# Rescheduling of the first-half combine, a separate load of the second half's shared-expert rows, and router scatters issued per block

A Trainium2 kernel in raw Bass for eight cores, reviewed for correctness before it was run.

## The reference

~~~python
import numpy as np
import jax
import jax.numpy as jnp
def _softmax(x, axis=-1):
    return jax.nn.softmax(x, axis=axis)
def _gelu(x):
    return jax.nn.gelu(x, approximate=True)
def _silu(x):
    return jax.nn.silu(x)
def _sigmoid(x):
    return jax.nn.sigmoid(x)
def _layernorm(x, axis=-1, eps=1e-5):
    m = jnp.mean(x, axis=axis, keepdims=True)
    v = jnp.var(x, axis=axis, keepdims=True)
    return (x - m) / jnp.sqrt(v + eps)
def _scatter_add(tgt, idx, src, axis=0):
    return tgt.at[idx].add(src)
def _segment_sum(src, seg, n):
    return jax.ops.segment_sum(src, seg, n)
kernel_name = 'mk_sandwich_d1_jaxref_1024_5518d8'
def setup_inputs(seed: int = 0):
    np.random.seed(seed)
    _w = jnp.asarray
    def _L0_attn_setup():
        import jax, jax.numpy as jnp
        from jax import lax
        import numpy as np
        D_MODEL = 1024
        D_STATE = 16
        D_CONV = 4
        EXPAND = 2
        D_INNER = EXPAND * D_MODEL
        B, L = (2, 2048)
        key = jax.random.key(seed)
        ks = jax.random.split(key, 8)
        s = 0.02
        x = jax.random.normal(ks[0], (B, L, D_MODEL), dtype=jnp.float32)
        in_proj_w = jax.random.normal(ks[1], (D_MODEL, 2 * D_INNER), dtype=jnp.float32) * s
        conv_w = jax.random.normal(ks[2], (D_INNER, 1, D_CONV), dtype=jnp.float32) * 0.2
        conv_b = jax.random.normal(ks[3], (D_INNER,), dtype=jnp.float32) * 0.02
        x_proj_w = jax.random.normal(ks[4], (D_INNER, 2 * D_STATE + 1), dtype=jnp.float32) * s
        dt_w = jax.random.normal(ks[5], (D_INNER,), dtype=jnp.float32) * 0.1
        dt_b = jnp.full((D_INNER,), -2.0, dtype=jnp.float32)
        A_log = jnp.log(jnp.broadcast_to(jnp.arange(1, D_STATE + 1, dtype=jnp.float32), (D_INNER, D_STATE)))
        Dp = jnp.ones((D_INNER,), dtype=jnp.float32)
        out_proj_w = jax.random.normal(ks[6], (D_INNER, D_MODEL), dtype=jnp.float32) * s
        return {'x': x, 'in_proj_w': in_proj_w, 'conv_w': conv_w, 'conv_b': conv_b, 'x_proj_w': x_proj_w, 'dt_w': dt_w, 'dt_b': dt_b, 'A_log': A_log, 'D': Dp, 'out_proj_w': out_proj_w}
    _L0_attn_in = _L0_attn_setup()
    def _L0_ffn_setup():
        import jax, jax.numpy as jnp
        import numpy as np
        B, L, D = (2, 2048, 1024)
        E = 15
        H = D * 1
        K = 3
        T = 1.0
        key = jax.random.key(seed)
        ks = jax.random.split(key, 12)
        s = 0.02
        return {'x': jax.random.normal(ks[0], (B, L, D), dtype=jnp.float32), 'router_W': jax.random.normal(ks[1], (D, E), dtype=jnp.float32) * s, 'router_b': jnp.zeros((E,), dtype=jnp.float32), 'sW1': jax.random.normal(ks[2], (D, H), dtype=jnp.float32) * s, 'sb1': jnp.zeros((H,), dtype=jnp.float32), 'sW2': jax.random.normal(ks[3], (H, D), dtype=jnp.float32) * s, 'sb2': jnp.zeros((D,), dtype=jnp.float32), 'eW1': jax.random.normal(ks[4], (E, D, H), dtype=jnp.float32) * s, 'eb1': jnp.zeros((E, H), dtype=jnp.float32), 'eW2': jax.random.normal(ks[5], (E, H, D), dtype=jnp.float32) * s, 'eb2': jnp.zeros((E, D), dtype=jnp.float32)}
    _L0_ffn_in = _L0_ffn_setup()
    _d = {
        "L0_attn_x": _L0_attn_in["x"],
        "L0_attn_in_proj_w": _L0_attn_in["in_proj_w"],
        "L0_attn_conv_w": _L0_attn_in["conv_w"],
        "L0_attn_conv_b": _L0_attn_in["conv_b"],
        "L0_attn_x_proj_w": _L0_attn_in["x_proj_w"],
        "L0_attn_dt_w": _L0_attn_in["dt_w"],
        "L0_attn_dt_b": _L0_attn_in["dt_b"],
        "L0_attn_A_log": _L0_attn_in["A_log"],
        "L0_attn_D": _L0_attn_in["D"],
        "L0_attn_out_proj_w": _L0_attn_in["out_proj_w"],
        "L0_ffn_router_W": _L0_ffn_in["router_W"],
        "L0_ffn_router_b": _L0_ffn_in["router_b"],
        "L0_ffn_sW1": _L0_ffn_in["sW1"],
        "L0_ffn_sb1": _L0_ffn_in["sb1"],
        "L0_ffn_sW2": _L0_ffn_in["sW2"],
        "L0_ffn_sb2": _L0_ffn_in["sb2"],
        "L0_ffn_eW1": _L0_ffn_in["eW1"],
        "L0_ffn_eb1": _L0_ffn_in["eb1"],
        "L0_ffn_eW2": _L0_ffn_in["eW2"],
        "L0_ffn_eb2": _L0_ffn_in["eb2"],
    }
    _x0 = _d["L0_attn_x"]
    _d["L0_attn_x"] = jax.random.normal(jax.random.fold_in(jax.random.key(seed), 1), (8, 2048, 1024), dtype=_x0.dtype)
    del _x0
    return _d
def reference(L0_attn_x, L0_attn_in_proj_w, L0_attn_conv_w, L0_attn_conv_b, L0_attn_x_proj_w, L0_attn_dt_w, L0_attn_dt_b, L0_attn_A_log, L0_attn_D, L0_attn_out_proj_w, L0_ffn_router_W, L0_ffn_router_b, L0_ffn_sW1, L0_ffn_sb1, L0_ffn_sW2, L0_ffn_sb2, L0_ffn_eW1, L0_ffn_eb1, L0_ffn_eW2, L0_ffn_eb2):
    def _L0_attn_ref(x, in_proj_w, conv_w, conv_b, x_proj_w, dt_w, dt_b, A_log, D, out_proj_w):
        import jax, jax.numpy as jnp
        from jax import lax
        import numpy as np
        D_MODEL = 1024
        D_STATE = 16
        D_CONV = 4
        EXPAND = 2
        D_INNER = EXPAND * D_MODEL
        B, L = (2, 2048)
        b, l, _ = x.shape
        d_inner, d_state = A_log.shape
        d_conv = conv_w.shape[-1]
        xz = jnp.einsum('bld,de->ble', x, in_proj_w)
        x_, z = jnp.split(xz, 2, axis=-1)
        xc = jnp.transpose(x_, (0, 2, 1))
        xc = lax.conv_general_dilated(xc, conv_w, window_strides=(1,), padding=[(d_conv - 1, 0)], feature_group_count=d_inner, dimension_numbers=('NCH', 'OIH', 'NCH'))
        xc = xc + conv_b[None, :, None]
        x_ = jax.nn.silu(jnp.transpose(xc, (0, 2, 1)))
        bcd = jnp.einsum('ble,ep->blp', x_, x_proj_w)
        Bm = bcd[..., :d_state]
        C = bcd[..., d_state:2 * d_state]
        dt = jax.nn.softplus(bcd[..., -1:] * dt_w + dt_b)
        A = -jnp.exp(A_log)
        dA = jnp.exp(dt[..., None] * A)
        dBx = (dt * x_)[..., None] * Bm[:, :, None, :]
        def step(h, inp):
            dA_t, dBx_t, C_t = inp
            h = dA_t * h + dBx_t
            y_t = jnp.einsum('bdn,bn->bd', h, C_t)
            return (h, y_t)
        h0 = jnp.zeros((b, d_inner, d_state), dtype=x.dtype)
        xs = (jnp.swapaxes(dA, 0, 1), jnp.swapaxes(dBx, 0, 1), jnp.swapaxes(C, 0, 1))
        _, ys = lax.scan(step, h0, xs)
        y = jnp.swapaxes(ys, 0, 1) + x_ * D
        y = y * jax.nn.silu(z)
        return jnp.einsum('ble,ed->bld', y, out_proj_w)
    def _L0_ffn_ref(x, router_W, router_b, sW1, sb1, sW2, sb2, eW1, eb1, eW2, eb2):
        import jax, jax.numpy as jnp
        import numpy as np
        B, L, D = (2, 2048, 1024)
        E = 15
        H = D * 1
        K = 3
        T = 1.0
        b, l, d = x.shape
        n = b * l
        xt = x.reshape(n, d)
        shared = jax.nn.relu(xt @ sW1 + sb1) @ sW2 + sb2
        logits = xt @ router_W + router_b
        probs = jax.nn.softmax(logits / T, axis=-1)
        top_p, top_i = jax.lax.top_k(probs, K)
        cw = jnp.zeros((n, E), dtype=probs.dtype)
        cw = cw.at[jnp.arange(n)[:, None], top_i].set(top_p)
        h = jax.nn.relu(jnp.einsum('nd,edh->neh', xt, eW1) + eb1)
        ye = jnp.einsum('neh,ehd->ned', h, eW2) + eb2
        routed = jnp.einsum('ned,ne->nd', ye, cw)
        return (shared + routed).reshape(b, l, d)
    x = L0_attn_x
    x = x + _layernorm(_L0_attn_ref(_layernorm(x, axis=-1), L0_attn_in_proj_w, L0_attn_conv_w, L0_attn_conv_b, L0_attn_x_proj_w, L0_attn_dt_w, L0_attn_dt_b, L0_attn_A_log, L0_attn_D, L0_attn_out_proj_w), axis=-1)
    x = x + _layernorm(_L0_ffn_ref(_layernorm(x, axis=-1), L0_ffn_router_W, L0_ffn_router_b, L0_ffn_sW1, L0_ffn_sb1, L0_ffn_sW2, L0_ffn_sb2, L0_ffn_eW1, L0_ffn_eb1, L0_ffn_eW2, L0_ffn_eb2), axis=-1)
    return x
~~~

## The kernel before

This version passed the check below.

Parts that the change does not touch are left out, as marked.

~~~python
import contextlib
import numpy as np
import concourse.bass as bass
import concourse.mybir as mybir
from concourse.bass_utils import run_bass_kernel_spmd
F32 = mybir.dt.float32
F16 = mybir.dt.float16
BF16 = mybir.dt.bfloat16
I32 = mybir.dt.int32
U32 = mybir.dt.uint32
AL = mybir.AluOpType
ACT = mybir.ActivationFunctionType
AX = mybir.AxisListType
D = 1024
DI = 2048
L = 2048
NS = 16
NE = 15
NG = 16
T = 512
NQ = L // T
NB = L // 128
EPS = 1e-5
XR = 20
HB = 8
NSU = 4
NU = NSU + NE
CAP = 256
NRT = 2 * NE
SHARED = NE * CAP
LAST = 256
KC = {}
NCW = 0
# ... lines 34 to 37 left out
NFW = 728 + 3 * NRT + 6 * HB
# ... lines 39 to 45 left out
class Unit:
    def __init__(self, half, expert, part, buf, lead):
        self.half, self.expert, self.part, self.buf, self.lead = half, expert, part, buf, lead
        self.routed = expert < NE
# ... lines 50 to 87 left out
UNITS, PIECES = make_units()
# ... lines 89 to 95 left out
    return before(i) < 0 or UNITS[before(i)].expert != UNITS[i].expert
def shared(n):
    return [i for i, u in enumerate(UNITS) if not u.routed and 4 * u.half + u.part == n][0]
def routed_before(i):
    return max([k for k in range(i) if UNITS[k].routed], default=-1)
def early(i):
    return UNITS[i].at[("w1", 0)] < LAST
S14 = shared(6)
E0 = [i for i, u in enumerate(UNITS) if u.half == 1 and u.routed][0]
def comb_steps():
    out = {}
    for b in range(8):
        out[(0, b)] = (LAST + 5 if b == 0 else UNITS[S14].at[("w2", 1, 1)] if b == 1
                       else UNITS[E0].at[("mT", 0)] - 8 + b)
        out[(1, b)] = END1 + 5 + b
    return out
def make_plan():
    p = Plan()
    for tb in range(4):
        p.put(p.act, -1, "norm1", 0, tb)
        p.put(p.pe, -1, "lnT", 0, tb)
        p.put(p.act, -1, "ev_lnT", 0, tb)
    p.put(p.dve, -1, "diags")
    p.put(p.act, -1, "consts")
    for g in range(NG + 1):
        if g < NG:
# ... lines 122 to 134 left out
    for q in range(NQ + 1):
# ... lines 136 to 191 left out
                p.put(p.pe, o + 58 + g, "zin", q + 1, g)
                p.put(p.act, o + 59 + g, "ev_zin", q + 1, g)
            p.put(p.act, o + 62, "siluz", q + 1, 0)
        if q >= 1:
            f = UNITS[shared(2 * q - 2)]
            a = f.at[("w1", 3)] + 5 if q < NQ else f.at[("w1", 0)] + 9
            p.put(p.dve, a, "r_max", q - 1)
            p.put(p.act, a + 1, "r_exp", q - 1)
            p.put(p.dve, a + 2, "r_top", q - 1)
            p.put(p.pe, a + 3, "rank", q - 1)
            p.put(p.act, a + 4, "ev_rank", q - 1)
            p.put(p.dve, a + 5, "r_slot", q - 1)
            p.put(p.pool, a + 5 + (q < NQ), "scatter", q - 1)
    for h in range(2):
        n = LAST - 26 if h == 0 else UNITS[E0].at[("w2", 0, 0)]
        p.put(p.pe, n, "cwT", h)
        p.put(p.act, n + 1, "ev_cwT", h)
    for step, t in PIECES:
        p.put(p.pe, step, *t)
        p.put(p.act, step + 1, *{"mT": ("ev_mT",), "w1": ("relu",), "w2": ("ev_w2",)}[t[0]], *t[1:])
    for i, u in enumerate(UNITS):
        if u.routed:
            for a in range(2):
                soon = UNITS[i - 1].at[("mT", a)] if u.lead and UNITS[i - 1].routed else u.at[("mT", a)] - 5
                p.put(p.pool, soon, "gather", i, a)
    for i, u in enumerate(UNITS):
        for rw in range(2):
            p.put(p.pool, u.at[("w2", 1, rw)] + 1, "y", i, rw)
    for i, u in enumerate(UNITS):
        if loads(i) and early(i):
            k = before(i)
            for m in range(2):
                for piece in range(2):
                    at = 64 + 9 if k < 0 else UNITS[k].at[("w1", 2 * piece + 1) if m == 0 else ("w2", piece, 1)] + 1
                    p.put(p.pool, at, "load", i, m, piece)
    for (h, b), s in comb_steps().items():
        p.put(p.pe, s, "comb", h, b)
        first = (h, b) == (0, 0)
        p.put(p.dve, s + 1, "st4", h, b)
        p.put(p.act, s + 1 + first, "norm4", h, b)
        p.put(p.dve, s + 3, "fin", h, b)
    return p
F_KINDS = ("lnT", "xin", "conv", "zin", "xproj", "op", "x3T", "cwT")
T_KINDS = ("logit", "rank", "mT")
class Order:
    def __init__(self, plan):
        self.f, self.t = {}, {}
        self.step = {}
        self.units = []
        self.unit_of = {}
        self.unit_end = {}
        for step in sorted(plan.pe):
# ... lines 244 to 276 left out
def build_program():
# ... lines 278 to 281 left out
    def din(name, shape, dt=F32):
        return nc.dram_tensor(name, list(shape), dt, kind="ExternalInput").ap()
    def dscr(name, shape, dt):
        return nc.dram_tensor(name, list(shape), dt, kind="Internal").ap()
# ... lines 286 to 297 left out
    out_t = nc.dram_tensor("out", [L, D], F32, kind="ExternalOutput").ap()
# ... lines 299 to 310 left out
    with st:
        def sb(name, shape, dt=F32):
            return st.enter_context(nc.sbuf_tensor(name, list(shape), dt))
        def sem(name):
            return st.enter_context(nc.semaphore(name))
# ... lines 316 to 404 left out
        FB = [st.enter_context(nc.psum_tensor("ps_f%d" % i, [128, 512], F32)) for i in range(2)]
        YB = st.enter_context(nc.psum_tensor("ps_y", [128, 512], F32))
        TBK = st.enter_context(nc.psum_tensor("ps_t", [128, 512], F32))
        AB = [st.enter_context(nc.psum_tensor("ps_a%d" % i, [128, 512], F32)) for i in range(2)]
        CB = [st.enter_context(nc.psum_tensor("ps_c%d" % i, [128, 512], F32)) for i in range(2)]
# ... lines 410 to 435 left out
        block = st.enter_context(nc.Block())
        def wbuf(buf, m, piece):
            w = ((wa[:, 0, :], wa[:, 1, :]), (w_late[:, 0, :], w_late[:, 1, :]), (w_xr, w_wr), (w_zr, w_ab))[buf][m]
            return w[:, piece * 4096:(piece + 1) * 4096]
# ... lines 440 to 460 left out
        def xc(h, b):
            if h == 0:
                return (ds[:, 0:D], ds[:, D:2 * D], zr[:, 16:20, :].rearrange("p a n -> p (a n)").bitcast(F32),
                        xr[:, 16:20, :].rearrange("p a n -> p (a n)").bitcast(F32))[b % 4]
            return (w_zr, w_ab)[b // 4][:, 2048 * (b % 4):2048 * (b % 4 + 1)].bitcast(F32)
        def cg(h, b):
            if h == 0:
                if b % 4 >= 2:
                    return w_zr[:, (b % 4 - 2) * 4096:(b % 4 - 1) * 4096]
                return (av, bv)[b % 4].rearrange("p a n t -> p (a n t)")[:, 0:4096].bitcast(BF16)
            return (wa[:, 0, :], wa[:, 1, :], w_xr, w_wr)[b // 2][:, (b % 2) * 4096:(b % 2 + 1) * 4096]
        def banks(h, b):
            return ((CB, FB, AB) if h == 0 else (FB, CB, AB))[b % 3]
        def fbk(task):
            return FB[od.f[task] % 2]
        XT_IX = {key: n for n, key in enumerate(od.xt)}
        XL_IX = {key: n for n, key in enumerate(od.xl)}
        X3_VAL, X2_VAL = {}, {}
        count = [0, 0]
        for n, key in enumerate(od.xl):
            count[n % 2] += key[0] == "l2"
            X3_VAL[key] = 16 * count[n % 2]
        count = [0, 0]
        for n, key in enumerate(od.xt):
            count[n % 2] += key[0] == "l2"
# ... lines 486 to 499 left out
        def sp_prog(sy):
# ... lines 501 to 513 left out
            def load_unit(n):
# ... lines 515 to 519 left out
                if u[0] == "w":
                    if u[2] < 4:
                        sy.wait_ge(d_wxs, 64)
                    else:
                        first = od.unit_of[("w", 0, u[2])]
                        sy.wait_ge(d_ws[first % 2], 16 * (first // 2 + 1))
                    sy.dma_start(wr[:, n % 2, :], scr_in[u[2]]).then_inc(d_w[n % 2], 16)
                else:
# ... lines 528 to 540 left out
            def store_bc(q):
                sy.wait_ge(a_bc, q + 1)
                sy.dma_start(scr_dt[q:q + 1, :], bcd[32:33, :]).then_inc(d_bcs, 16)
                sy.wait_ge(a_fev, od.f[("xproj", q)] + 1)
                sy.dma_start(scr_bc[q], bch[:]).then_inc(d_bcs, 16)
                sy.wait_ge(d_bcs, 32 * (q + 1))
# ... lines 547 to 577 left out
            def load_e(i, m, piece):
                x, k = UNITS[i], before(i)
                if k >= 0:
                    if m == 0:
                        sy.wait_ge(p_w1, 4 * k + 2 + 2 * piece)
                    else:
                        sy.wait_ge(p_c, 4 * k + 2 + 2 * piece)
                    if x.buf == 0 and early(k):
                        sy.wait_ge(d_ep[2 * m + piece], 16 * LOAD_IX[k])
                elif x.buf == 1:
                    sy.wait_ge(v_hc, LAST)
                else:
                    sy.wait_ge(p_y, LAST)
                    sy.wait_ge(p_f, od.f[("op", NQ - 1, 1, 3)] + 1)
                    if x.buf == 3:
# ... lines 593 to 595 left out
                else:
                    sy.wait_ge(d_ce[0], 32)
                sy.dma_start(wbuf(x.buf, m, piece), scr_e[x.expert, m, piece]).then_inc(e_done(i, m, piece), 16)
            def store_cw(h):
                sy.wait_ge(v_cwf, 2 * h + 2)
                sy.dma_start(scr_cw[h], pr[:].rearrange("p b e -> p (b e)")).then_inc(d_cw, 16)
            def load_xc(h, b):
                for slot in range(2):
                    sy.wait_ge(d_x2s[slot], X2_VAL[last_of(od.xt, slot, 2 * h + 1)])
                if h == 0:
                    if b < 2:
                        sy.wait_ge(p_y, LAST)
                        sy.wait_ge(v_wdt, LAST // 4)
                    elif b < 4:
                        sy.wait_ge(p_y, LAST)
                        sy.wait_ge(p_f, od.f[("op", NQ - 1, 1, 3)] + 1)
                    else:
                        sy.wait_ge(d_xc[b - 4], 48)
                else:
                    last = max(i for i, u in enumerate(UNITS) if u.buf == 3)
                    if b < 4:
                        sy.wait_ge(p_w1, 4 * last + 2 * (b // 2) + 2)
                    else:
                        sy.wait_ge(p_c, 4 * last + 2 * (b // 2 - 2) + 2)
                blk = 8 * h + b
                sy.dma_start(xc(h, b), scr_x2[blk * 128:(blk + 1) * 128, :]).then_inc(d_xc[b], 16)
            def load_cg(h, b):
                if h == 0:
                    if b < 2:
                        sy.wait_ge(p_y, LAST)
                    elif b < 4:
                        sy.wait_ge(p_f, od.f[("op", NQ - 1, 1, 3)] + 1)
                    else:
                        sy.wait_ge(p_cb, b - 3)
                done = 1 + max(i for i, u in enumerate(UNITS) if u.half == h)
                for rw in range(2):
                    sy.wait_ge(d_ys[rw], 16 * done)
                if h == 1:
                    sy.wait_ge(p_c, 4 * done)
                sy.dma_start(cg(h, b), scr_y[h].rearrange("(t k) n -> t (k n)", k=4)[128 * b:128 * (b + 1), :]
                             ).then_inc(d_xc[b], 16)
            def store_out(h, b):
                blk = 8 * h + b
                sy.wait_ge(v_out, blk + 1)
                sy.dma_start(out_t[blk * 128:(blk + 1) * 128, :], xc(h, b)).then_inc(d_xc[b], 16)
            sy.dma_start(kc[:], pk_c).then_inc(d_c, 16)
            load_xt(0)
            load_xt(1)
            sy.dma_start(km[:], pk_m).then_inc(d_m, 16)
            for n in range(2, 4):
                sy.dma_start(xrow(n), x_in[n * 128:(n + 1) * 128, :]).then_inc(d_wo3[n - 2], 16)
            sy.dma_start(k_fst, pk_f).then_inc(d_f, 16)
# ... lines 648 to 664 left out
            for h in range(2):
                sy.dma_start(scr_si[h][0:NRT * 128, :].rearrange("(p n) c -> p (n c)", p=128), k_zero).then_inc(d_zi, 16)
            for n in range(2):
                sy.wait_ge(d_wf[n], 16)
                sy.dma_start(scr_in[od.units[n][2]], wr[:, n, :]).then_inc(d_ws[n], 16)
            n_unit = 2
            for step in range(0, plan.end):
# ... lines 672 to 727 left out
                        n_xt += 1
                    if tb < 2:
                        store_x3(NQ - 1, tb)
                for task in MOE_AT.get(step, []):
                    if task[0] == "load":
                        load_e(*task[1:])
                    elif task[0] == "x3":
                        store_x3(*task[1:])
                    elif task[0] == "cw":
                        store_cw(*task[1:])
                    elif task[0] == "xc":
                        load_xc(*task[1:])
                    elif task[0] == "cg":
                        load_cg(*task[1:])
                    elif task[0] == "out":
                        store_out(*task[1:])
            for b in range(8):
                sy.wait_ge(d_xc[b], 96)
            slow_sp(sy)
        def pool_prog(g):
            def load_first(n):
                if n >= 2:
                    g.wait_ge(p_f, od.f[od.unit_end[od.units[n - 2]]] + 1)
                    g.wait_ge(d_ws[n % 2], 16 * ((n - 2) // 2 + 1))
                g.dma_start(wr[:, n % 2, :], w_in[od.units[n][2]]).then_inc(d_wf[n % 2], 16)
            def gather(i, a):
                x = UNITS[i]
                k = routed_before(i)
                if k >= 0:
                    g.wait_ge(p_t, od.t[("mT", k, a)] + 1)
                g.wait_ge(v_x2, u_read(i))
                for slot in range(2):
                    g.wait_ge(d_x3s[slot], X3_VAL[last_of(od.xl, slot, 2 * x.half + 1)])
                g.indirect_dma_start(xg(a), None, scr_x3[x.half],
                                     bass.IndirectOffsetOnAxis(sinfo[:, x.half, 2 * x.expert + a, 0:1], 0)
                                     ).then_inc(d_xg[a], 16)
            def scatter(q):
                h, b0 = q // 2, 4 * (q % 2)
                if q == 0:
                    g.wait_ge(d_zi, 32)
                g.wait_ge(v_slot, q + 1)
                for b in range(b0, b0 + 4):
                    for k in range(3):
                        g.indirect_dma_start(scr_si[h], bass.IndirectOffsetOnAxis(sli[:, h, k, b:b + 1], 0),
                                             info[:, k, b, :], None).then_inc(d_sc, 16)
                if q % 2 == 1:
                    g.wait_ge(d_sc, 24 * 16 * (h + 1))
                    g.dma_start(sinfo[:, h], scr_si[h][0:NRT * 128, :].rearrange("(t p) c -> p t c", p=128)
                                ).then_inc(d_si, 16)
                    g.wait_ge(d_si, 16 * (h + 1))
            def load_e(i, m, piece):
                x, k = UNITS[i], before(i)
                if k >= 0:
                    if m == 0:
                        g.wait_ge(p_w1, 4 * k + 2 + 2 * piece)
                    else:
                        g.wait_ge(p_c, 4 * k + 2 + 2 * piece)
                if x.routed:
                    g.wait_ge(d_ce[1], 16 * 30)
                else:
                    g.wait_ge(d_ce[0], 32)
                g.dma_start(wbuf(x.buf, m, piece), scr_e[x.expert, m, piece]).then_inc(e_done(i, m, piece), 16)
            def store_y(i, rw):
                x = UNITS[i]
                g.wait_ge(a_cev, 4 * i + 2 + rw + 1)
                if x.routed:
                    g.indirect_dma_start(scr_y[x.half], bass.IndirectOffsetOnAxis(sinfo[:, x.half, 2 * x.expert + rw, 2:3], 0),
                                         ysc[:, rw, :], None, bounds_check=bound, oob_is_err=False
                                         ).then_inc(d_ys[rw], 16)
                else:
                    row = 256 * x.part + 128 * rw
                    g.dma_start(scr_y[x.half].rearrange("(t k) n -> t k n", k=4)[row:row + 128, 3, :],
                                ysc[:, rw, :]).then_inc(d_ys[rw], 16)
            bound = g.to_reg(4 * (L // 2) - 1)
            for mg in range(4):
# ... lines 803 to 810 left out
            for step in range(0, plan.end):
# ... lines 812 to 821 left out
                    src = (s_w1, s_w2)[wi] if e == 15 else (e_w1, e_w2)[wi][e]
                    g.wait_ge(v_hc, step)
                    g.dma_start(scr_e[e, wi], src).then_inc(d_ce[n_cast >= 2], 16)
                    n_cast += 1
                for task in plan.pool.get(step, []):
                    if task[0] == "gather":
                        gather(task[1], task[2])
                    elif task[0] == "load":
                        load_e(*task[1:])
                    elif task[0] == "y":
                        store_y(*task[1:])
                    elif task[0] == "scatter":
                        scatter(task[1])
        def dve_prog(v):
            cnt = [0]
            def chain(inst):
                inst.then_inc(v_chain, 1)
                cnt[0] += 1
                v.wait_ge(v_chain, cnt[0])
            def stats(src, mv, done):
                v.bn_stats(bst[:, 0, :], src[:, 0:512])
                chain(v.bn_stats(bst[:, 1, :], src[:, 512:1024]))
                chain(v.bn_aggr(mv[:, 0:2], bst[:]))
                v.tensor_scalar(mv[:, 2:3], mv[:, 0:1], -1.0, None, AL.mult).then_inc(done, 1)
            def st2(q, tb):
                v.wait_ge(a_fev, od.f[("op", q, 1, tb)] + 1)
                stats(usl(q, tb), mv2[:, tb, :], v_s2)
            def x2(q, tb):
# ... lines 850 to 867 left out
            def st4(h, b):
# ... lines 869 to 873 left out
                chain(v.bn_aggr(mv4[:, n % 2, 0:2], bst[:]))
                v.tensor_scalar(mv4[:, n % 2, 2:3], mv4[:, n % 2, 0:1], -1.0, None, AL.mult).then_inc(v_s4, 1)
            def fin(h, b):
                n = 8 * h + b
                v.wait_ge(a_n4, n + 1)
                for dh in range(2):
                    out = xc(h, b)[:, dh * 512:(dh + 1) * 512]
                    inst = v.scalar_tensor_tensor(out, banks(h, b)[dh][:], mv4[:, n % 2, 3:4], out, AL.mult, AL.add)
                inst.then_inc(v_out, 1)
            def r_max(q):
                bs = slice(4 * (q % 2), 4 * (q % 2) + 4)
# ... lines 885 to 1021 left out
        def act_prog(s):
# ... lines 1023 to 1052 left out
            def wait_xl(l_n):
                if l_n >= 2:
# ... lines 1055 to 1057 left out
                    else:
                        s.wait_ge(p_f, od.f[("x3T", pq, ptb)] + 1)
                        s.wait_ge(d_x3s[l_n % 2], X3_VAL[od.xl[l_n - 2]])
            def norm2(q, tb):
# ... lines 1062 to 1087 left out
                else:
                    chain(s.activation(mv[:, 2:3], mv[:, 0:1], ACT.Identity, scale=-1.0 / D))
                    chain(s.activation(xl[:, l_n % 2, :], xt[:, x_n % 2, :], ACT.Square, bias=mv[:, 2:3],
                                       accum_out=mv[:, 1:2]))
                    rstd(mv, 1.0 / D)
                s.activation(xl[:, l_n % 2, :], xt[:, x_n % 2, :], ACT.Identity,
                             scale=mv[:, 3:4], bias=mv[:, 2:3]).then_inc(a_n3, 1)
            def norm4(h, b):
                n = 8 * h + b
                mv = mv4[:, n % 2, :]
                s.wait_ge(v_s4, n + 1)
                rstd(mv)
                s.wait_ge(d_xc[b], 48 * h + 32)
                s.activation(xc(h, b), xc(h, b), ACT.Identity, bias=mv[:, 2:3]).then_inc(a_n4, 1)
            def ev_lnT(q, tb):
                wait_f(("lnT", q, tb))
                s.copy(xlnT[:, :, tb * 128:(tb + 1) * 128],
                       fbk(("lnT", q, tb))[:].bitcast(BF16).rearrange("p (k n) -> p k n", k=8)).then_inc(a_fev, 1)
            def ev_xin(q, g):
                n = 16 * q + g
                if n >= 2:
                    s.wait_ge(p_f, od.f[("conv", (n - 2) // 16, (n - 2) % 16)] + 1)
                if q == 0 and g == 0:
                    s.wait_ge(k_dia, 1)
                chain(s.copy(upre[:, n % 2, 0:3], carry[:, g, 0:3]))
                wait_f(("xin", q, g))
                s.copy(carry[:, g, 0:3], fbk(("xin", q, g))[:, T - 3:T])
                s.copy(upre[:, n % 2, 3:T + 3], fbk(("xin", q, g))[:]).then_inc(a_fev, 1)
            def ev_conv(q, g):
                wait_f(("conv", q, g))
# ... lines 1118 to 1121 left out
                s.activation(xr[:, xs(q, g), :], fbk(("conv", q, g))[:], ACT.Identity,
                             bias=k_conv_b[:, g:g + 1]).then_inc(a_fev, 1)
            def silux(q, b):
                s.wait_ge(a_fev, od.f[("conv", q, 4 * b + 3)] + 1)
                sl = xs(q, 4 * b)
                s.activation(xr[:, sl:sl + 4, :], xr[:, sl:sl + 4, :], ACT.Silu).then_inc(a_sx, 1)
            def ev_zin(q, g):
                wait_f(("zin", q, g))
                if (q, g) == (0, 8):
                    for m in range(6):
                        s.wait_ge(d_dgs[m], 16 * len(range(m, NG, 6)))
                s.copy(zr[:, xs(q, g), :], fbk(("zin", q, g))[:]).then_inc(a_fev, 1)
            def siluz(q, b):
                s.wait_ge(a_fev, od.f[("zin", q, 4 * b + 3)] + 1)
                sl = xs(q, 4 * b)
                s.activation(zr[:, sl:sl + 4, :], zr[:, sl:sl + 4, :], ACT.Silu).then_inc(a_sz, 1)
            def ev_xproj(q):
# ... lines 1139 to 1141 left out
                s.copy(bcd[32:33, :], fbk(("xproj", q))[32:33, :]).then_inc(a_bc, 1)
                s.copy(bch[:], fbk(("xproj", q))[0:32, :]).then_inc(a_fev, 1)
            def ev_op(q, half, tb):
                task = ("op", q, half, tb)
                wait_f(task)
                if half == 0 and tb == 0:
                    if q < NQ - 1:
                        last = [i for i, u in enumerate(UNITS) if u.at[("w1", 3)] < od.step[task]]
                        if last:
                            s.wait_ge(p_w1, 4 * (last[-1] + 1))
                    else:
                        s.wait_ge(a_fev, od.f[("zin", q, NG - 1)] + 1)
                dst = usl(q, tb)[:, half * 512:(half + 1) * 512]
                if q == NQ - 1:
                    s.copy(dst, fbk(task)[:]).then_inc(a_fev, 1)
                    return
                chain(s.activation(dst, fbk(task)[:], ACT.Square, scale=1.0 / 32, accum_out=mv2[:, tb, 6 + half:7 + half]))
                s.activation(dst, fbk(task)[:], ACT.Identity, accum_out=mv2[:, tb, 4 + half:5 + half]).then_inc(a_fev, 1)
            def ev_x3T(q, tb):
                task = ("x3T", q, tb)
                wait_f(task)
                n = 2 * q + tb // 2
                if n == 7:
                    s.wait_ge(v_hcp, LAST)
                    s.wait_ge(v_hc, LAST)
                elif n >= 1:
                    pq, ptb = (q, 1) if tb >= 2 else (q - 1, 3)
                    s.wait_ge(p_t, od.t[("logit", pq, ptb)] + 1)
                    s.wait_ge(p_w1, 4 * shared(n - 1) + 4)
                s.copy(x3r(n)[:, :, (tb % 2) * 128:(tb % 2 + 1) * 128],
                       fbk(task)[:].bitcast(BF16).rearrange("p (k n) -> p k n", k=8)).then_inc(a_fev, 1)
            def ev_logit(q, tb):
                s.wait_ge(p_t, od.t[("logit", q, tb)] + 1)
# ... lines 1175 to 1188 left out
            def ev_cwT(h):
                wait_f(("cwT", h))
                s.copy(cT(h), fbk(("cwT", h))[0:16, :].bitcast(BF16).rearrange("p (b n) -> p b n", b=HB)
                       ).then_inc(a_fev, 1)
            def ev_mT(i, a):
                s.wait_ge(p_t, od.t[("mT", i, a)] + 1)
                if i >= 1:
                    s.wait_ge(p_w1, 4 * i)
                s.wait_ge(v_x2, u_read(i))
                s.copy(xgT[:, :, a * 128:(a + 1) * 128],
                       TBK[:].bitcast(BF16).rearrange("p (k n) -> p k n", k=8)).then_inc(a_tev, 1)
            def relu(i, c):
                if i == 0 and c == 0:
                    s.wait_ge(d_b1, 32)
                s.wait_ge(p_w1, 4 * i + c + 1)
                s.wait_ge(p_c, 4 * i)
                for hb in (2 * c, 2 * c + 1):
                    inst = s.activation(hT[:, hb, :], AB[c % 2][:, (hb % 2) * 256:(hb % 2 + 1) * 256], ACT.Relu,
# ... lines 1207 to 1300 left out
        def pe_prog(t):
# ... lines 1302 to 1337 left out
            def conv(q, g):
# ... lines 1339 to 1343 left out
                else:
                    t.wait_ge(d_dg[n % 2], 16 * (n // 2 - 7))
                    w = dg[:, n % 2, :]
                t.wait_ge(a_fev, od.f[("xin", q, g)] + 1)
                for k in range(4):
                    inst = t.matmul(ps[:], w[:, k * 128:(k + 1) * 128], upre[:, n % 2, k:k + T],
# ... lines 1350 to 1360 left out
            def op(q, half, tb):
# ... lines 1362 to 1372 left out
                inst.then_inc(p_f, 1)
            def x3T(q, tb):
                ps = f_free(("x3T", q, tb))
                n = XL_IX[("l2", q, tb)]
# ... lines 1377 to 1381 left out
            def logit(q, tb):
                t_free(("logit", q, tb))
                t.wait_ge(a_fev, od.f[("x3T", q, tb)] + 1)
                for k in range(8):
                    t.matmul(TBK[:, 0:NE], x3r(2 * q + tb // 2)[:, k, (tb % 2) * 128:(tb % 2 + 1) * 128], k_rw[:, k, :],
# ... lines 1387 to 1399 left out
            def cw_T(h):
                ps = f_free(("cwT", h))
                t.wait_ge(v_cw, 2 * h + 2)
                if h == 1:
                    t.wait_ge(v_out, 8)
                for b in range(HB):
                    inst = t.transpose(ps[0:16, :].bitcast(BF16)[:, b * 128:(b + 1) * 128], cwm[:, h, b, :], k_eye)
                inst.then_inc(p_f, 1)
            def ysum(step):
# ... lines 1409 to 1418 left out
                inst.then_inc(p_y, 1)
            def mT(i, a):
                t_free(("mT", i, a))
                t.wait_ge(d_xg[a], 16 * RT_IX[i])
# ... lines 1423 to 1425 left out
                inst.then_inc(p_t, 1)
            def w1(i, c):
                x = UNITS[i]
                if c % 2 == 0 and LOAD_IX[i]:
                    t.wait_ge(e_done(i, 0, c // 2), 16 * LOAD_IX[i])
                if i == E0 and c == 0:
                    t.wait_ge(v_out, 8)
                if c == 0 and x.routed:
                    t.wait_ge(a_tev, od.t[("mT", i, 1)] + 1)
                elif c == 0:
                    n = 4 * x.half + x.part
                    t.wait_ge(a_fev, od.f[("x3T", n // 2, 2 * (n % 2) + 1)] + 1)
                rows = xgT if x.routed else x3r(4 * x.half + x.part)
                if 4 * i + c >= 2:
                    t.wait_ge(a_relu, 4 * i + c - 1)
                w = wbuf(x.buf, 0, c // 2).rearrange("p (k n) -> p k n", k=8)
                for hb in (2 * c, 2 * c + 1):
                    for k in range(8):
                        inst = t.matmul(AB[c % 2][:, (hb % 2) * 256:(hb % 2 + 1) * 256],
                                        w[:, k, (hb % 4) * 128:(hb % 4 + 1) * 128], rows[:, k, :],
                                        start=(k == 0), stop=(k == 7))
                inst.then_inc(p_w1, 1)
            def w2(i, dh, rw):
                buf = UNITS[i].buf
                if rw == 0 and LOAD_IX[i]:
                    t.wait_ge(e_done(i, 1, dh), 16 * LOAD_IX[i])
                if dh == 0 and rw == 0:
                    t.wait_ge(a_relu, 4 * i + 4)
                    if i == S14:
                        t.wait_ge(v_out, 1)
                n = 4 * i + 2 * dh + rw
                if n >= 2:
                    t.wait_ge(a_cev, n - 1)
                w = wbuf(buf, 1, dh).rearrange("p (k n) -> p k n", k=8)
                for k in range(8):
                    inst = t.matmul(CB[rw][:], hT[:, k, rw * 128:(rw + 1) * 128], w[:, k, :],
                                    start=(k == 0), stop=(k == 7))
                inst.then_inc(p_c, 1)
            def comb(h, b):
                ps = banks(h, b)
                done = (S14 if b == 0 else E0) if h == 0 else len(UNITS)
                if b >= 3:
                    t.wait_ge(v_out, 8 * h + b - 2)
                if b < 3 or h == 0 and b == 3:
                    if ps is CB:
                        t.wait_ge(a_cev, 4 * done)
                    elif ps is AB:
                        t.wait_ge(a_relu, 4 * done)
                    elif h == 0:
                        t.wait_ge(a_fev, od.f[("x3T", NQ - 1, 3)] + 1)
                t.wait_ge(d_xc[b], 48 * h + 32)
                t.wait_ge(a_fev, od.f[("cwT", h)] + 1)
                for dh in range(2):
                    for k in range(4):
                        t.matmul(ps[dh][:], k_eye, cg(h, b)[:, k * D + dh * 512:k * D + (dh + 1) * 512], start=(k == 0), stop=False)
                    inst = t.matmul(ps[dh][:], cT(h)[:, b, :], k_b2[:, dh * 512:(dh + 1) * 512], start=False, stop=True)
                inst.then_inc(p_cb, 1)
            t.wait_ge(d_m, 16)
            for step in steps:
                if 1 <= step <= LAST:
                    ysum(step - 1)
                for task in plan.pe.get(step, []):
                    kind, arg = task[0], task[1:]
# ... lines 1489 to 1554 left out
        def slow_pe(t):
# ... lines 1556 to 1558 left out
            with t.If_ne(flag, 0):
                t.wait_ge(v_out, 16)
                for q in range(NQ):
                    t.wait_ge(z_x, 64 * (q + 1))
# ... lines 1563 to 1595 left out
        def slow_act(s):
# ... lines 1597 to 1599 left out
            with s.If_ne(flag, 0):
                for q in range(NQ):
# ... lines 1602 to 1607 left out
                    for e in range(16):
# ... lines 1609 to 1611 left out
                        for hb in range(8):
                            s.wait_ge(z_h, 8 * n + hb + 1)
                            s.activation(z_hT[:, hb, :], AB[hb % 2][:], ACT.Relu, bias=b1[:, e, hb:hb + 1]).then_inc(z_r, 1)
                    for tb in range(4):
                        n = 4 * q + tb
# ... lines 1617 to 1628 left out
        def slow_dve(v):
# ... lines 1630 to 1636 left out
            with v.If_ne(flag, 0):
                for q in range(NQ):
                    v.wait_ge(z_cw, 16 * (q // 2 + 1))
                    for e in range(16):
                        for tb in range(4):
                            for dh in range(2):
# ... lines 1643 to 1648 left out
                                if e == 0:
                                    v.tensor_scalar(acc, CB[dh][:], cw, None, AL.mult).then_inc(z_a, 1)
                                else:
                                    v.scalar_tensor_tensor(acc, CB[dh][:], cw, acc, AL.mult, AL.add).then_inc(z_a, 1)
                    v.wait_ge(z_a, 128 * (q + 1))
                    for tb in range(4):
# ... lines 1655 to 1660 left out
                        then(v.bn_aggr(mv4[:, 0, 0:2], bst[:]))
                        v.tensor_scalar(mv4[:, 0, 2:3], mv4[:, 0, 0:1], -1.0, None, AL.mult).then_inc(z_s, 1)
                        v.wait_ge(z_n, n + 1)
                        v.scalar_tensor_tensor(xt[:, 0, :], z_acc[:, tb, :], mv4[:, 0, 3:4], xt[:, 0, :],
                                               AL.mult, AL.add).then_inc(z_f, 1)
        MOE_AT = {}
        def put_moe(step, *task):
            MOE_AT.setdefault(step, []).append(task)
        for i, u in enumerate(UNITS):
# ... lines 1670 to 1674 left out
                        if k >= 0:
                            at = UNITS[k].at[("w1", 2 * piece + 1) if m == 0 else ("w2", piece, 1)] + 1
                        elif u.buf == 1:
                            at = LAST + 1
                        else:
                            at = op_end if u.buf != 3 else comb_steps()[(0, 7)] + 1
                        if i == E0:
                            at = UNITS[S14].at[("w1", 0)] + 3
                        elif i == E0 + 1:
                            at = UNITS[S14].at[("w1", 0)] + 4
                        put_moe(at, "load", i, m, piece)
        for h in range(2):
            put_moe([s_ for s_ in plan.pool for t_ in plan.pool[s_] if t_ == ("scatter", 2 * h + 1)][0], "cw", h)
        for tb in range(2, 4):
            put_moe(UNITS[S14].at[("w1", 0)] + tb - 1, "x3", NQ - 1, tb)
        last_z = [u for u in UNITS if u.buf == 3][-1]
        for (h, b), s_ in comb_steps().items():
            soon = LAST + 2 if b < 2 else UNITS[S14].at[("w1", 0)] if b < 4 else comb_steps()[(h, b - 4)] + 5
            put_moe(soon if h == 0 else last_z.at[("w2", 1, 1)] + 2, "xc", h, b)
            put_moe(soon if h == 0 else END1 + 3, "cg", h, b)
            put_moe(s_ + 3, "out", h, b)
        for step_ in MOE_AT:
            MOE_AT[step_].sort(key=lambda k_: k_[0] == "load")
        block.sync(sp_prog)
        block.gpsimd(pool_prog)
        block.scalar(act_prog)
        block.vector(dve_prog)
        block.tensor(pe_prog)
    return nc
def _layout_inputs(inputs):
    import ml_dtypes
    a = {k: np.asarray(v) for k, v in inputs.items()}
    c = np.ascontiguousarray
    g = {}
    g["w_in"] = c(a["L0_attn_in_proj_w"].reshape(8, 128, 8, 4, 128).transpose(2, 1, 3, 0, 4).reshape(8, 128, 4096))
    g["w_out"] = c(a["L0_attn_out_proj_w"].reshape(2, 8, 128, 2, 512).transpose(3, 0, 2, 1, 4).reshape(2, 2, 128, 4096))
    fields = {
# ... lines 1712 to 1716 left out
        "io_e": np.tile(np.arange(NE, dtype=np.float32), (128, 1)),
        "io_s": np.tile(CAP * np.arange(NE, dtype=np.float32), (128, 1)),
        "over": SHARED + np.arange(3 * HB * 128, dtype=np.float32).reshape(3 * HB, 128).T,
        "cst": np.tile(np.array([[EPS, 1.0, -0.5, 0.0]], np.float32), (128, 1)),
# ... lines 1721 to 1768 left out
~~~

## The change

The eight combine steps of half 0 now run back to back just before the first routed unit of half 1, on the same FB, CB, AB bank rotation that half 1 already uses. For half 1, the shared-expert quarter of each combine tile is fetched early, as soon as the weight buffer beneath it is finished with, so the load after the last expert moves three quarters of the data. The router's scatter is split into four per-block Pool tasks, spread over several steps except in the last quarter, so that other Pool work can go between them. Semaphore totals for `d_xc` are raised to match the extra load.

~~~diff
--- before.py
+++ after.py
@@ -104,10 +104,9 @@
 E0 = [i for i, u in enumerate(UNITS) if u.half == 1 and u.routed][0]
 def comb_steps():
     out = {}
     for b in range(8):
-        out[(0, b)] = (LAST + 5 if b == 0 else UNITS[S14].at[("w2", 1, 1)] if b == 1
-                       else UNITS[E0].at[("mT", 0)] - 8 + b)
+        out[(0, b)] = UNITS[E0].at[("mT", 0)] - 8 + b
         out[(1, b)] = END1 + 5 + b
     return out
 def make_plan():
     p = Plan()
@@ -200,9 +199,10 @@
             p.put(p.dve, a + 2, "r_top", q - 1)
             p.put(p.pe, a + 3, "rank", q - 1)
             p.put(p.act, a + 4, "ev_rank", q - 1)
             p.put(p.dve, a + 5, "r_slot", q - 1)
-            p.put(p.pool, a + 5 + (q < NQ), "scatter", q - 1)
+            for b in range(4):
+                p.put(p.pool, a + 6 + b * (1 + q % 2) if q < NQ else a + 5, "scatter", q - 1, b)
     for h in range(2):
         n = LAST - 26 if h == 0 else UNITS[E0].at[("w2", 0, 0)]
         p.put(p.pe, n, "cwT", h)
         p.put(p.act, n + 1, "ev_cwT", h)
@@ -225,11 +225,10 @@
                     at = 64 + 9 if k < 0 else UNITS[k].at[("w1", 2 * piece + 1) if m == 0 else ("w2", piece, 1)] + 1
                     p.put(p.pool, at, "load", i, m, piece)
     for (h, b), s in comb_steps().items():
         p.put(p.pe, s, "comb", h, b)
-        first = (h, b) == (0, 0)
         p.put(p.dve, s + 1, "st4", h, b)
-        p.put(p.act, s + 1 + first, "norm4", h, b)
+        p.put(p.act, s + 1, "norm4", h, b)
         p.put(p.dve, s + 3, "fin", h, b)
     return p
 F_KINDS = ("lnT", "xin", "conv", "zin", "xproj", "op", "x3T", "cwT")
 T_KINDS = ("logit", "rank", "mT")
@@ -469,9 +468,9 @@
                     return w_zr[:, (b % 4 - 2) * 4096:(b % 4 - 1) * 4096]
                 return (av, bv)[b % 4].rearrange("p a n t -> p (a n t)")[:, 0:4096].bitcast(BF16)
             return (wa[:, 0, :], wa[:, 1, :], w_xr, w_wr)[b // 2][:, (b % 2) * 4096:(b % 2 + 1) * 4096]
         def banks(h, b):
-            return ((CB, FB, AB) if h == 0 else (FB, CB, AB))[b % 3]
+            return (FB, CB, AB)[b % 3]
         def fbk(task):
             return FB[od.f[task] % 2]
         XT_IX = {key: n for n, key in enumerate(od.xt)}
         XL_IX = {key: n for n, key in enumerate(od.xl)}
@@ -618,8 +617,18 @@
                     else:
                         sy.wait_ge(p_c, 4 * last + 2 * (b // 2 - 2) + 2)
                 blk = 8 * h + b
                 sy.dma_start(xc(h, b), scr_x2[blk * 128:(blk + 1) * 128, :]).then_inc(d_xc[b], 16)
+            def load_sh(b):
+                last = [i for i, u in enumerate(UNITS) if u.buf == (0 if b < 4 else 2)][-1]
+                if b // 2 % 2 == 0:
+                    sy.wait_ge(p_w1, 4 * last + 4)
+                else:
+                    sy.wait_ge(p_c, 4 * last + 4)
+                for rw in range(2):
+                    sy.wait_ge(d_ys[rw], 16 * (last + 1))
+                sy.dma_start(cg(1, b)[:, 3 * D:4 * D], scr_y[1].rearrange("(t k) n -> t k n", k=4)[128 * b:128 * (b + 1), 3, :]
+                             ).then_inc(d_xc[b], 16)
             def load_cg(h, b):
                 if h == 0:
                     if b < 2:
                         sy.wait_ge(p_y, LAST)
@@ -631,9 +640,11 @@
                 for rw in range(2):
                     sy.wait_ge(d_ys[rw], 16 * done)
                 if h == 1:
                     sy.wait_ge(p_c, 4 * done)
-                sy.dma_start(cg(h, b), scr_y[h].rearrange("(t k) n -> t (k n)", k=4)[128 * b:128 * (b + 1), :]
+                k = 4 if h == 0 else 3
+                sy.dma_start(cg(h, b)[:, 0:k * D],
+                             scr_y[h].rearrange("(t k) n -> t (k n)", k=4)[128 * b:128 * (b + 1), 0:k * D]
                              ).then_inc(d_xc[b], 16)
             def store_out(h, b):
                 blk = 8 * h + b
                 sy.wait_ge(v_out, blk + 1)
@@ -736,14 +747,16 @@
                     elif task[0] == "cw":
                         store_cw(*task[1:])
                     elif task[0] == "xc":
                         load_xc(*task[1:])
+                    elif task[0] == "sh":
+                        load_sh(task[1])
                     elif task[0] == "cg":
                         load_cg(*task[1:])
                     elif task[0] == "out":
                         store_out(*task[1:])
             for b in range(8):
-                sy.wait_ge(d_xc[b], 96)
+                sy.wait_ge(d_xc[b], 112)
             slow_sp(sy)
         def pool_prog(g):
             def load_first(n):
                 if n >= 2:
@@ -760,18 +773,17 @@
                     g.wait_ge(d_x3s[slot], X3_VAL[last_of(od.xl, slot, 2 * x.half + 1)])
                 g.indirect_dma_start(xg(a), None, scr_x3[x.half],
                                      bass.IndirectOffsetOnAxis(sinfo[:, x.half, 2 * x.expert + a, 0:1], 0)
                                      ).then_inc(d_xg[a], 16)
-            def scatter(q):
-                h, b0 = q // 2, 4 * (q % 2)
+            def scatter(q, tb):
+                h, b = q // 2, 4 * (q % 2) + tb
                 if q == 0:
                     g.wait_ge(d_zi, 32)
                 g.wait_ge(v_slot, q + 1)
-                for b in range(b0, b0 + 4):
-                    for k in range(3):
-                        g.indirect_dma_start(scr_si[h], bass.IndirectOffsetOnAxis(sli[:, h, k, b:b + 1], 0),
-                                             info[:, k, b, :], None).then_inc(d_sc, 16)
-                if q % 2 == 1:
+                for k in range(3):
+                    g.indirect_dma_start(scr_si[h], bass.IndirectOffsetOnAxis(sli[:, h, k, b:b + 1], 0),
+                                         info[:, k, b, :], None).then_inc(d_sc, 16)
+                if b == 7:
                     g.wait_ge(d_sc, 24 * 16 * (h + 1))
                     g.dma_start(sinfo[:, h], scr_si[h][0:NRT * 128, :].rearrange("(t p) c -> p t c", p=128)
                                 ).then_inc(d_si, 16)
                     g.wait_ge(d_si, 16 * (h + 1))
@@ -830,9 +842,9 @@
                         load_e(*task[1:])
                     elif task[0] == "y":
                         store_y(*task[1:])
                     elif task[0] == "scatter":
-                        scatter(task[1])
+                        scatter(task[1], task[2])
         def dve_prog(v):
             cnt = [0]
             def chain(inst):
                 inst.then_inc(v_chain, 1)
@@ -1096,9 +1108,9 @@
                 n = 8 * h + b
                 mv = mv4[:, n % 2, :]
                 s.wait_ge(v_s4, n + 1)
                 rstd(mv)
-                s.wait_ge(d_xc[b], 48 * h + 32)
+                s.wait_ge(d_xc[b], 32 if h == 0 else 96)
                 s.activation(xc(h, b), xc(h, b), ACT.Identity, bias=mv[:, 2:3]).then_inc(a_n4, 1)
             def ev_lnT(q, tb):
                 wait_f(("lnT", q, tb))
                 s.copy(xlnT[:, :, tb * 128:(tb + 1) * 128],
@@ -1450,10 +1462,8 @@
                 if rw == 0 and LOAD_IX[i]:
                     t.wait_ge(e_done(i, 1, dh), 16 * LOAD_IX[i])
                 if dh == 0 and rw == 0:
                     t.wait_ge(a_relu, 4 * i + 4)
-                    if i == S14:
-                        t.wait_ge(v_out, 1)
                 n = 4 * i + 2 * dh + rw
                 if n >= 2:
                     t.wait_ge(a_cev, n - 1)
                 w = wbuf(buf, 1, dh).rearrange("p (k n) -> p k n", k=8)
@@ -1462,19 +1472,18 @@
                                     start=(k == 0), stop=(k == 7))
                 inst.then_inc(p_c, 1)
             def comb(h, b):
                 ps = banks(h, b)
-                done = (S14 if b == 0 else E0) if h == 0 else len(UNITS)
+                done = E0 if h == 0 else len(UNITS)
                 if b >= 3:
                     t.wait_ge(v_out, 8 * h + b - 2)
-                if b < 3 or h == 0 and b == 3:
-                    if ps is CB:
-                        t.wait_ge(a_cev, 4 * done)
-                    elif ps is AB:
-                        t.wait_ge(a_relu, 4 * done)
-                    elif h == 0:
-                        t.wait_ge(a_fev, od.f[("x3T", NQ - 1, 3)] + 1)
-                t.wait_ge(d_xc[b], 48 * h + 32)
+                elif ps is CB:
+                    t.wait_ge(a_cev, 4 * done)
+                elif ps is AB:
+                    t.wait_ge(a_relu, 4 * done)
+                elif h == 0:
+                    t.wait_ge(a_fev, od.f[("x3T", NQ - 1, 3)] + 1)
+                t.wait_ge(d_xc[b], 32 if h == 0 else 96)
                 t.wait_ge(a_fev, od.f[("cwT", h)] + 1)
                 for dh in range(2):
                     for k in range(4):
                         t.matmul(ps[dh][:], k_eye, cg(h, b)[:, k * D + dh * 512:k * D + (dh + 1) * 512], start=(k == 0), stop=False)
@@ -1683,17 +1692,19 @@
                         elif i == E0 + 1:
                             at = UNITS[S14].at[("w1", 0)] + 4
                         put_moe(at, "load", i, m, piece)
         for h in range(2):
-            put_moe([s_ for s_ in plan.pool for t_ in plan.pool[s_] if t_ == ("scatter", 2 * h + 1)][0], "cw", h)
+            put_moe([s_ for s_ in plan.pool for t_ in plan.pool[s_] if t_ == ("scatter", 2 * h + 1, 0)][0], "cw", h)
         for tb in range(2, 4):
             put_moe(UNITS[S14].at[("w1", 0)] + tb - 1, "x3", NQ - 1, tb)
         last_z = [u for u in UNITS if u.buf == 3][-1]
         for (h, b), s_ in comb_steps().items():
-            soon = LAST + 2 if b < 2 else UNITS[S14].at[("w1", 0)] if b < 4 else comb_steps()[(h, b - 4)] + 5
+            soon = LAST + 2 if b < 2 else UNITS[S14].at[("w1", 0)] if b < 4 else comb_steps()[(h, b - 4)] + 4
             put_moe(soon if h == 0 else last_z.at[("w2", 1, 1)] + 2, "xc", h, b)
             put_moe(soon if h == 0 else END1 + 3, "cg", h, b)
             put_moe(s_ + 3, "out", h, b)
+            if h == 1:
+                put_moe([u for u in UNITS if u.buf == (0 if b < 4 else 2)][-1].at[("w2", 1, 1)] + 3, "sh", b)
         for step_ in MOE_AT:
             MOE_AT[step_].sort(key=lambda k_: k_[0] == "load")
         block.sync(sp_prog)
         block.gpsimd(pool_prog)
~~~

## The check

The check is the build for the chip, then a run in the instruction-level simulator with its race detector on. The run must end, and the outputs must be finite and agree with the reference within bounds. The ways it can end:

A. it passes
B. a data race: two accesses to the same memory (SBUF, PSUM or DRAM) that nothing orders, a PSUM bank conflict among them
C. a semaphore race: a wait that different increments can meet, or an increment or clear that is not ordered with a wait and can change what the wait sees
D. deadlock or hang: instructions wait on each other for ever, whether the build finds the cycle, the simulator stops, or the run times out
E. NaN or inf turns up in an output or on the way
F. wrong values: finite, but they differ from the reference by more than the check allows
G. a read of memory that was never written or still holds another tile's data, or an access out of bounds
H. the build refuses the kernel: no space, an operand or instruction that the hardware rules do not allow, or a check of the builder such as low-precision accumulation
I. the chip stops the program with an error

## The review, before the run

**`d_xc[b]` counts.** Half 0 adds xc 16, cg 16 and out 16, which is 48. Half 1 adds sh, xc, cg and out, which is 64.
- PE and ACT wait for 32 in half 0 and 96 in half 1. 96 = 48 + 3·16, so all three loads must land.
- `store_out(1, b)` comes only after `v_out`, so it cannot help reach 96. The final wait of 112 is the full total.
- The dangerous wait is `sy.wait_ge(d_xc[b - 4], 48)`, which an early sh could satisfy in place of the output store. SP issues in order, and sh sits behind the last buffer-0 or buffer-2 unit. That unit follows `w1(E0, 0)`, which waits for `v_out` 8. Safe.

**`load_sh` destination.** `cg(1, b)` lies in wa[0], wa[1], w_xr, w_wr for b//2 = 0..3. These are `wbuf(0,0)`, `wbuf(0,1)`, `wbuf(2,0)` and `wbuf(2,1)`.
- The code takes the last unit with buffer 0 or 2, and waits for `p_w1` or `p_c` at 4·last+4 to match. No later weight load targets that buffer.
- `load_cg` now writes only 0:3D and sh writes 3D:4D, so the two do not overlap.

**`load_sh` source.** Shared rows go to slot k = 3. All shared units of half 1 should precede `last`, and `d_ys[rw] >= 16*(last+1)` covers their stores.
- `ysc[:, rw, :]` is one buffer per rw, so the next store should be unable to start before the previous one completes. That guard is in omitted lines. `load_cg(0, ...)` already relied on the same kind of intermediate count.
- Routed indirect stores of later units may still be writing `scr_y[1]`. They should land in slots 0..2, so the bytes are disjoint.
- A detector that charges an indirect write with the whole tensor would complain. The old version already left several indirect stores to one DRAM tensor in flight, though all from Pool. The SP read beside them is new.

**PSUM banks, half 0.**
- b=0 on FB waits for the eviction of x3T(3,3).
- b=1 on CB waits for `a_cev` 4·E0.
- b=2 on AB waits for `a_relu` 4·E0.
- b≥3 waits for `v_out >= b-2`, which is fin of b−3 on the same bank.
- Later users are held: `w1(E0,0)` and `cw_T(1)` wait for `v_out` 8. The removed `v_out` 1 wait in `w2` protected only the old early CB combine.

**Deadlock on PE.** With base = mT0(E0) − 8, comb(0,1) on CB runs at base+1 and needs every w2 of units below E0 to be issued first.
- The old CB combine with this wait ran at base+3, so the old pass proves only base+3.
- Unit pieces are put in the plan before combines. A last w2 at base+1 therefore still precedes the combine, and its eviction precedes norm4(0,1) on ACT.
- Only a last w2 at base+2 or base+3 would hang. With one piece per step and six or eight steps left for combines, that does not arise. `make_units` is omitted.

**SP order, half 0.** out(0,0) is at base+3; out(0,1), xc(0,4) and cg(0,4) are at base+4. Each wait refers to earlier SP work, to a combine PE can reach or, for `d_ys`, to Pool's stores of half 0's units. `load_cg` needs `p_cb >= b-3`, which matches comb(0, b−4).

**`mv4` reuse.** fin(n) is queued before st4(n+2) in the same DVE step, the pattern half 1 already used.

**Scatter.** Each half still makes 24 increments of 16, and only b=7 waits for 384·(h+1) and loads `sinfo`. The "cw" lookup uses the new three-element tuple, and the step is unchanged.
- For q=2 the `sinfo` load moves from a+6 to a+9. `gather` has no semaphore on `sinfo` and depends on Pool program order, so the first routed gather of half 0 must be at a+9 or later.
- The spacing of 1 for even q keeps this short. The step itself is in omitted code.

**Numerics.** The arithmetic is unchanged.

Least trust: the SP read of `scr_y[1]` beside in-flight indirect stores, then the `sinfo`-before-gather order.

A 73%, B 10%, C 3%, D 5%, E 1%, F 2%, G 4%, H 1%, I 1%.

Forecast: A.

## The result

The version passed the check. It also gave the right result on a Trainium2 chip.

## Which parts matter

Each of these was run through the same check:

- the change without its part at lines 635 to 745 (from `sy.dma_start(cg(h, b), scr_y[h].rearrange("(t k) n -> t (k n)", k=4)[1`) of the kernel before: deadlocked ("DeadlockException: Deadlock detected! / simulate(): machine quiescent with 5 timeline(s) still parked — deadlock: /   core 0 I-1124: parked on SemWait { wait: SyncWait { sync_type: semaphore, id: 192, ant_name: Some("v_out"), wait_mode: sem_ge_imm, wait_value: Some(9), wait_reg: None }, receive_overhead_ns: 0 }")
- the change without its part at lines 1100 to 1476 (from `s.wait_ge(d_xc[b], 48 * h + 32)`) of the kernel before: deadlocked ("DeadlockException: Deadlock detected! / simulate(): machine quiescent with 5 timeline(s) still parked — deadlock: /   core 0 I-13288: parked on SemWait { wait: SyncWait { sync_type: semaphore, id: 207, ant_name: Some("a_tev"), wait_mode: sem_ge_imm, wait_value: Some(49), wait_reg: None }, receive_overhead_ns: 11 }")

## Why

**`d_xc[b]` carries the change.** In half 0 it gains 16 from each of `load_xc`, `load_cg` and `store_out`, 48 in all. In half 1 it gains 16 from each of `load_sh`, `load_xc`, `load_cg` and `store_out`, which makes 112.

PE and ACT wait for `32 if h == 0 else 96`. The half-1 store waits `sy.wait_ge(v_out, blk + 1)`, which follows that combine. So 96 needs all six earlier DMAs, and no other set of increments can meet it. The 112 at the end is the full total.

**First run with a part left out.** It drops the `"sh"` branch in SP's task loop, so `load_sh` is planned but never issued, while the waits for 96 on PE and ACT stay. It also puts back the four-quarter cg load, whose waits are unchanged, and SP's final wait of 96, which comes after the hang. `d_xc[0]` then stops at 48 + 16 + 16 = 80.

- On PE, `comb(1, 0)` waits for 96, and on ACT `norm4(1, 0)` does too, so `fin(1, 0)` never makes the ninth `v_out`.
- On SP, after the xc and cg loads, `store_out(1, 0)` waits for `v_out` 9. Its own 16 would complete 96.

The printed wait, `v_out` at 9, is that store. `comb(1, 3)` also waits for 9, but PE is held earlier, at `comb(1, 0)`.

**Second run.** It restores four things. The half-1 wait of 80, in `norm4` and `comb`, is lower and cannot add a hang. The choice of `S14` as `done` for b = 0 has no effect, since that block is now on FB, where `done` is not used. The x3T wait for b = 3 is already met by `comb(0, 0)`. That leaves `if i == S14: t.wait_ge(v_out, 1)` in `w2`.

The first `v_out` comes from `fin(0, 0)`, which needs `comb(0, 0)`. That combine moved from `LAST + 5` to `UNITS[E0].at[("mT", 0)] - 8`. If `w2(S14, 0, 0)` stands before it on PE, PE waits for work it has not reached.

The step numbers lie in omitted lines, so this order is inferred by elimination. The printed `a_tev` 49 is one of five parked timelines and does not name the wait. Moving the combine therefore required removing that guard.

**PSUM banks.** `comb(0, 0)` on FB waits for the eviction of x3T(3,3). `comb(0, 1)` on CB waits for `a_cev` 4·E0, and `comb(0, 2)` on AB for `a_relu` 4·E0. From b = 3, `t.wait_ge(v_out, 8 * h + b - 2)` is fin of b − 3, the last reader of the same bank. `w1(E0, 0)` and `cw_T(1)` wait for `v_out` 8. If the last users of buffers 0 and 2 are at or after E0, which the omitted `make_units` decides, this order also keeps sh away from every half-0 wait on `d_xc`.

**The early load.** `load_sh` takes the last user of buffer 0 or 2 and waits for `4 * last + 4` on the matching semaphore, so the weights underneath are finished with. It writes 3D:4D, and `load_cg(1, b)` writes 0:3D. Leaving the cg load at four quarters would write the same bytes twice (not run).

**Smaller slips, not run on their own.** Keeping 80 for half 1 would let sh plus xc release the combine before cg lands. Keeping the two-element tuple in the "cw" lookup would index an empty list at build time.

**What stays open.** The pass shows the `sinfo` order, the reuse of `info[:, k, b, :]` in both halves, and the `scr_y[1]` read beside later stores to be clean in the simulated run. The lines that would explain `info` and `ysc` are omitted.

## On a chip

The version gave the right result on a Trainium2 chip, so little is left open, though nothing shown says how many runs that was. The Trainium skill's DMA page warns that DMAs sharing a semaphore can meet an intermediate count before an earlier one has landed. The full-total waits on `d_xc` avoid that, while `d_ys[rw] >= 16*(last+1)` depends on a store guard in omitted lines.

## The review in hindsight

The forecast was right. The deciding step was the count "96 = 48 + 3·16, so all three loads must land", together with seeing that `store_out(1, b)` follows `v_out` and cannot help. The first left-out run hangs on exactly that sum.

The review also placed the removed wait correctly: it "protected only the old early CB combine". It stopped there. It did not ask what keeping that wait would do, and the second left-out run indicates, by elimination, that the removal was necessary; the pass shows that it was harmless.

Two places were closed less firmly than they sound. The PE deadlock case ends with "that does not arise", which rests on a guess of one piece per step. The scatter check counted increments but did not mention that `info[:, k, b, :]` has no half index, so half 1 presumably writes, in omitted lines, over what half 0's now more spread scatters read. The run shows both to be harmless.

## What to carry to other kernels

When a change adds a DMA to a shared semaphore, recount the total for each phase and check that every wait equals the sum of all the DMAs it needs, with the later ones unable to contribute. One planned load that is never issued left 80 against 96 and hung the kernel. When work moves later on an engine, find every wait that counts on its result and stands earlier on that same engine. Such a guard has to move or go with the work, and what it protected has to be checked again.
